# A change to a kernel

A Trainium2 kernel in raw Bass. Each change is traced through the code before it is run; then its result is given, and at the end why.

## The inputs

From the reference program:

~~~python
kernel_name = 'mk_rec_standalone_d1_rec_r8_f6aee1'
~~~

The reference program's inputs, by name, type and shape:

~~~text
r_items: int32 [1024, 50]
r_inputs: int32 [1024, 50]
r_alias_inputs: int32 [1024, 50]
L0_rec_item_features: float32 [12501, 128]
L0_rec_adj_row: int32 [150000]
L0_rec_adj_col: int32 [150000]
L0_rec_adj_val: float32 [150000]
L0_rec_emb: float32 [12501, 128]
L0_rec_w_1: float32 [256, 128]
L0_rec_w_2: float32 [128, 1]
L0_rec_glu1_w: float32 [128, 128]
L0_rec_glu1_b: float32 [128]
L0_rec_glu2_w: float32 [128, 128]
~~~

## The kernel

This version passes the check below. Parts that the changes do not touch are left out, as marked.

~~~python
from contextlib import ExitStack
import numpy as np
import concourse.bass as bass
from concourse import mybir
F32 = mybir.dt.float32
BF16 = mybir.dt.bfloat16
F16 = mybir.dt.float16
I32 = mybir.dt.int32
ALU = mybir.AluOpType
ACT = mybir.ActivationFunctionType
AX = mybir.AxisListType
P = 128
N, D = 12501, 128
E = 150000
EP = 125
EC = E // EP
R = 256
NB = -(-N // R)
NBLK = NB * R // P
FULL, LAST = N // P, N % P
BG = 7
CHUNKS = [240] * 5
assert sum(CHUNKS) == EC and NB % BG == 0
W = 4
RING = 4
# ... lines 26 to 28 left out
ROUND = W * RING
PTURN = PW * PR
K = len(CHUNKS)
assert all(EP * c % P for c in CHUNKS)
TG = [-(-EP * c // P) for c in CHUNKS]
CAPS = [-(-(t + NB - 1) // ROUND) * ROUND for t in TG]
CMAX, CAPMAX = max(CHUNKS), max(CAPS)
TILES = sum(CAPS)
TPAD = TILES + ROUND
TILE0 = [sum(CAPS[:k]) for k in range(K + 1)]
TG0 = [sum(TG[:k]) for k in range(K + 1)]
COL0 = [sum(CHUNKS[:k]) for k in range(K + 1)]
# ... lines 41 to 50 stand in the diff
QT = -(-CAPMAX // P)
B, L = 1024, 50
ST = B // P
OBW = 512
OB = -(-N // OBW)
OG = 5
STAGES = 3
# ... lines 58 to 61 left out
PIECES = 7
# ... lines 63 to 68 left out
def build(nc, x, out):
    ctx = ExitStack()
    with ctx:
        def sb(name, shape, dt):
            return ctx.enter_context(nc.sbuf_tensor(name, shape, dt))
        def sem(name):
            return ctx.enter_context(nc.semaphore(name))
# ... lines 76 to 78 left out
        def view(words, shape, dt, at=None, parts=P):
            start = top[0] if at is None else at
            if at is None:
                top[0] += words
            assert start + words <= WORDS, (start, words)
            v = arena[0:parts, start:start + words]
            if dt is not F32:
                v = v.bitcast(dt)
            names = " ".join("abcd"[:len(shape)])
            sizes = {"abcd"[n]: s for n, s in enumerate(shape)}
            if len(shape) > 1:
                v = v.rearrange(f"p ({names}) -> p {names}", **sizes)
            return v
        ACCW = NBLK * D
        acc = view(ACCW, [ACCW], F32)[:, 0:NBLK * D]
        low = top[0]
        rows = view(CMAX, [CMAX], I32)
        cols = view(CMAX, [CMAX], I32)
        vals = view(CMAX, [CMAX], F32)
# ... lines 98 to 103 left out
        oh = view(CMAX * NB // 2, [NB * CMAX], BF16)
        cnt_at = top[0]
        seen = view(CMAX * NB // 2, [NB * CMAX], F16, at=cnt_at)
        picked = view(BG * CMAX, [BG, CMAX], F32, at=cnt_at + CMAX * NB // 2)
        oht = view(PR * PW * CAPMAX // 2, [PR, PW, CAPMAX], BF16)
        ohq = view(PR * PW * P // 2, [PR, P, PW], BF16)
        ohi = view(PR * PW * 2 * P // 2, [PR, 2 * P, PW], F16)
# ... lines 111 to 116 stand in the diff
        ids_at = kept_at + kept
        top[0] = max(top[0], ids_at + 7 * ST * L)
        sel = view(QT * CAPMAX, [QT, CAPMAX], F32)
        colf = view(QT * P, [QT * P], F32)
        colt = view(QT * P, [QT * P], F32)
        idx_s = view(TG0[K], [TG0[K]], I32)
        row_s = view(TPAD, [TPAD], F32)
        val_s = view(TPAD, [TPAD], F32)
        gath = view(GR * W * D, [GR * W * D], F32)
        hot = view(2 * W * R, [2, W, R], F32)
        total = view(ACCW, [ACCW], F32, at=low)
# ... lines 128 to 130 left out
        items_i, alias_i, inputs_i = (view(ST * L, [ST, L], I32, at=ids_at + n * ST * L) for n in range(3))
# ... lines 132 to 150 left out
        assert turn_at + OG * OBW <= top[0] - (2 * SG * D + 2 * D + 4 * P + L)
        assert max(top[0], layers) <= WORDS
        tiles_i = sb("tiles_i", [P, NB], I32)
        tiles_f = sb("tiles_f", [P, NB], F32)
        tiles_inc = sb("tiles_inc", [P, NB], F32)
        base = sb("base", [P, NB], F32)
        upto = sb("upto", [P, NB], F32)
# ... lines 158 to 167 stand in the diff
        pos = sb("pos", [L, D], F32)
        pos_t = sb("pos_t", [D, L], F32)
        pos_w = sb("pos_w", [D, L], F32)
        n_in, cinv = sb("n_in", [P, ST], F32), sb("cinv", [P, ST], F32)
        row_ss, row_n = sb("row_ss", [P, NBLK], F32), sb("row_n", [P, NBLK], F32)
        ss, root, rsc = sb("ss", [P, 2], F32), sb("root", [P, 2], F32), sb("rsc", [P, 2], F32)
        iota_q = sb("iota_q", [P, P, PW], BF16)
# ... lines 175 to 178 left out
        ident = sb("ident", [P, P], F32)
        below = sb("below", [P, P], F32)
        zero_b = sb("zero_b", [P, P], BF16)
        ones_f = sb("ones_f", [P, P], F32)
# ... lines 183 to 185 left out
        ps_rank = [bank("ps_rank0"), bank("ps_rank1")]
        ps_app = [ctx.enter_context(nc.psum_tensor(f"ps_app{n}", [P, W, R], F32)) for n in range(2)]
        s_rows, s_cols, s_vals = sem("rows_in"), sem("cols_in"), sem("vals_in")
        s_const = sem("constants_made")
        s_cz = sem("constants_cleared")
# ... lines 191 to 194 left out
        s_binof = sem("bin_of_tile")
# ... lines 196 to 198 left out
        s_based = sem("bases_picked")
        s_pickf = sem("picks_summed")
# ... lines 201 to 206 left out
        s_pz = sem("perm_banks_done")
        s_ev = sem("perm_banks_read")
        s_slot = sem("slots_in_table")
        s_colf = sem("columns_placed")
        s_ct, s_ctc = sem("columns_turned"), sem("columns_copied")
        s_dense = sem("columns_dense")
# ... lines 213 to 218 stand in the diff
        s_clear = sem("accumulator_clear")
        s_h1 = sem("layer1_done")
        s_h1w = sem("layer1_stored")
        s_emb = sem("embeddings_in")
        s_out = [sem(f"out_stored{n}") for n in range(STAGES)]
        s_w, s_w2 = sem("weights_in"), sem("weights2_in")
        s_wt, s_wtc = sem("weights_turned"), sem("weights_copied")
        s_sorted = sem("edges_sorted")
        s_ids = sem("session_ids_in")
        s_total = sem("total_begun")
        s_feat = sem("features_in")
# ... lines 230 to 239 left out
        s_seq = [[sem(f"seq{n}_{q}") for q in range(L // GL)] for n in range(2)]
# ... lines 241 to 277 left out
        def wait(eng, s, value):
            if not isinstance(value, int) or value > 0:
                eng.wait_ge(s, value)
# ... lines 281 to 289 left out
        def evacuate_scores(eng, mine, c, j):
# ... lines 291 to 295 left out
            eng.wait_ge(s_sc[b], n)
            eng.wait_ge(s_rsc, 2 * i + par + 1)
            eng.wait_ge(s_free, 2 * OG * i + m + 1)
            dst = stage[(2 * OG * i + m) % STAGES][:, (j % OG) * OBW:(j % OG) * OBW + w]
            scale = rsc[:, par:par + 1]
            if mine:
                ins = eng.activation(dst, ps_score[b][:, 0:w], ACT.Copy, scale=scale)
            else:
                ins = eng.tensor_scalar(dst, ps_score[b][:, 0:w], scale, None, ALU.mult)
            ins.then_inc(s_scev[b], 1)
        units = [c // PW for c in CHUNKS]
        phases = QUADS + [TILES // W]
# ... lines 308 to 331 stand in the diff
                    apply_turn(k, i * TURN, h)
                    if k + 1 < K:
                        for u in range(h * MIX // TURN, (h + 1) * MIX // TURN):
                            perm_turn(k + 1, i * MIX, u)
            loop(eng, rounds - 1, one)
            one(rounds - 1)
            if k + 1 < K:
# ... lines 339 to 383 stand in the diff
                sp.wait_ge(s_comb, q + 1)
                sp.dma_start(comb_v[:, q * w:q * w + w, :],
                             acc[:, q * w * D:(q + 1) * w * D].rearrange("p (b d) -> p b d", d=D)).then_inc(s_combw, 16)
            sp.sem_inc(s_free, STAGES)
            def landed(m):
                sp.wait_ge(s_out[m % STAGES], 16 * (m // STAGES + 1))
                sp.sem_inc(s_free, 1)
            pieces = OB // OG
            for t in range(ST):
                for q in range(pieces):
                    m = t * pieces + q
                    n = OB * (t % 2) + q * OG + OG - 1
                    sp.wait_ge(s_scev[0], OB * (t // 2) + n // 2 + 2)
                    sp.wait_ge(s_scev[1], OB * (t // 2) + (n + 1) // 2 + 1)
# ... lines 398 to 400 left out
                    if m:
                        landed(m - 1)
            landed(ST * pieces - 1)
        @block.gpsimd
        def _(pool):
            kw = dict(allow_small_or_imprecise_dtypes=True)
            pool.iota(iota_q[:], [[1, P], [0, PW]], base=0, channel_multiplier=0, **kw).then_inc(s_const, 1)
# ... lines 408 to 413 stand in the diff
            pool.wait_ge(s_cz, 3)
            pool.affine_select(out=ident[:], in_=ident[:], compare_op=ALU.not_equal, fill=1.0,
                               base=0, pattern=[[-1, P]], channel_multiplier=1).then_inc(s_const, 1)
            pool.affine_select(out=below[:], in_=ones_f[:], compare_op=ALU.is_ge, fill=0.0,
# ... lines 418 to 423 stand in the diff
                e, at = slice(0, EP), bass.ds(i * PTURN + h * PW, PW)
                pool.wait_ge(s_q, i * PR + h + 1)
# ... lines 426 to 447 stand in the diff
                    pool.wait_ge(s_sidx, 2 * i + par + 1)
                    pool.sem_inc(s_cz, 1)
                    for l in range(L):
                        if l % GL == 0:
                            pool.wait_ge(s_used, (2 * i + par) * (L // GL) + l // GL + 1)
                            pool.sem_inc(s_cz, 1)
                        pool.indirect_dma_start(
# ... lines 455 to 461 stand in the diff
            def link(ins):
                steps[0] = steps[0] + 1
                ins.then_inc(s_dve, 1)
                dve.wait_ge(s_dve, steps[0])
            def prep(k):
                c, at = CHUNKS[k], slice(0, CHUNKS[k])
                e = slice(0, EP)
                dve.wait_ge(s_rows, 16 * k + 16)
# ... lines 470 to 472 left out
                dve.wait_ge(s_cols, 16 * k + 16)
# ... lines 474 to 479 left out
                dve.wait_ge(s_vals, 16 * k + 16)
# ... lines 481 to 486 left out
                dve.sem_inc(s_prep, 1)
            def rank_first(k):
                c, e = CHUNKS[k], slice(0, EP)
                oh2, seen2 = (v[e, 0:NB * c].rearrange("p (b c) -> p b c", c=c) for v in (oh, seen))
                prep(k)
                for b in range(NB):
                    ins = dve.tensor_scalar(oh2[:, b, :], binb[e, 0:c], iota_r[e, b:b + 1], None, ALU.is_equal)
                ins.then_inc(s_oh, 1)
                dve.wait_ge(s_oh, k + 1)
                link(dve.tensor_tensor_scan(seen[e, 0:NB * c], ones_f[e, 0:1].to_broadcast([EP, NB * c]),
                                            oh[e, 0:NB * c], 0.0, ALU.mult, ALU.add))
                link(dve.tensor_copy(upto[e, :].unsqueeze(2), seen2[:, :, c - 1:c]))
                dve.tensor_copy(hist[e, 0:1], upto[e, 0:1])
# ... lines 500 to 508 stand in the diff
                link(dve.scalar_tensor_tensor(out=base[:], in0=tiles_inc[:], scalar=-1.0, in1=tiles_f[:],
                                              op0=ALU.add, op1=ALU.subtract))
# ... lines 511 to 516 stand in the diff
                                              op0=ALU.add, op1=ALU.add))
                link(dve.tensor_tensor(past[:], iota_tq[:].unsqueeze(2).to_broadcast([P, QT, NB - 1]),
# ... lines 519 to 525 stand in the diff
                    link(dve.tensor_scalar(sel[:, q, 0:TG[k]], iota_t[:, 0:TG[k]], tile_of[:, q:q + 1], None,
                                           ALU.is_equal))
            def rank_rest(k):
                c, e = CHUNKS[k], slice(0, EP)
                dve.wait_ge(s_row1, k + 1)
                to = slice(TILE0[k], TILE0[k + 1])
                link(dve.tensor_copy(tab[0:1, to], ps_rank[1][0:1, 0:CAPS[k]]))
                link(dve.scalar_tensor_tensor(out=slot_f[0:1, 0:CAPS[k]], in0=ps_rank[1][0:1, 0:CAPS[k]],
# ... lines 534 to 539 stand in the diff
                dve.wait_ge(s_rank, k + 1)
                link(dve.tensor_copy(pk[e, 0:c], ps_rank[0][e, 0:c]))
                link(dve.tensor_scalar(t0[e, 0:c], pk[e, 0:c], 7, None, ALU.arith_shift_right))
                link(dve.tensor_scalar(t1[e, 0:c], pk[e, 0:c], P - 1, None, ALU.bitwise_and))
                dve.scalar_tensor_tensor(out=tf[e, 0:c], in0=t0[e, 0:c], scalar=float(-MID), in1=binb[e, 0:c],
                                         op0=ALU.add, op1=ALU.add)
                link(dve.tensor_copy(qf[e, 0:c], t1[e, 0:c]))
            def make_unit(at0, n, k, made):
# ... lines 548 to 556 left out
                dve.tensor_tensor(ohi[e, n, P:2 * P, :], ohq[e, n], each(hi), ALU.mult).then_inc(s_pd, 1)
# ... lines 558 to 560 left out
            def perm_turn(k, first, u):
# ... lines 562 to 566 left out
            def evacuate(k):
# ... lines 568 to 578 left out
                dve.sem_inc(s_ev, 1)
                dve.wait_ge(s_ct, k + 1)
                dve.tensor_copy(colt, ps_rank[1][:, 0:QT * P]).then_inc(s_ctc, 1)
                dve.wait_ge(s_dense, k + 1)
                dve.tensor_copy(idx_s[:, TG0[k]:TG0[k + 1]], ps_rank[0][:, 0:TG[k]]).then_inc(s_idx, 1)
# ... lines 584 to 590 left out
            def start_apply(k):
                first = TILE0[k] if k < K else 0
                load_bins(first, 0)
                wait(dve, s_hot, mm_base[k])
                for n in range(2):
                    for u in range(W):
                        ins = make_hot(first + n * W + u, n, u)
                    ins.then_inc(s_hot, 1)
            def apply_turn(k, i, h):
                n = h % 2
                t = i * W + ((TILE0[k] if k < K else 0) + h * W)
                done = mm_base[k] * W + ADDED
# ... lines 603 to 605 left out
                dve.wait_ge(s_mm, mm_base[k] + i + h + 1)
                for u in range(W):
                    part = target(k)[:, bass.ds(offs[u], R)]
                    dve.wait_ge(s_acc, done + i * W + h * W + u)
                    ins = dve.tensor_tensor(part, part, ps_app[n][:, u, :], ALU.add)
                    ins.then_inc(s_acc, 1)
# ... lines 612 to 619 left out
            dve.sem_inc(s_acc, ADDED)
            dve.wait_ge(s_const, CONSTS)
# ... lines 622 to 628 left out
            dve.wait_ge(s_clear, CLEARED)
            evacuate(0)
            rank_first(1)
            rank_rest(1)
            for k in range(K):
                start_apply(k)
                if k + 1 < K:
                    start_perm(k + 1)
# ... lines 637 to 643 stand in the diff
            dve.tensor_tensor(total, total, acc, ALU.add).then_inc(s_total, 1)
            dve.wait_ge(s_ids, 48)
            link(dve.tensor_copy(items_f, items_i))
            link(dve.tensor_scalar(wrap, items_f, 0.0, float(N), ALU.is_lt, ALU.mult))
            link(dve.tensor_tensor(items_f, items_f, wrap, ALU.add))
            link(dve.tensor_scalar(items_f, items_f, 0.0, float(N - 1), ALU.max, ALU.min))
# ... lines 650 to 654 left out
            dve.wait_ge(s_total, 1)
            dve.sem_inc(s_sel, 1)
            start_apply(K)
            def select(i):
                dve.wait_ge(s_sel, ST * i + 1)
                for t in range(ST):
                    dve.scalar_tensor_tensor(out=scrap[:, t, :], in0=iota_r[:, 0:L], scalar=alias_f[:, t, bass.ds(i, 1)],
                                             in1=items_f[:, t, :], op0=ALU.is_equal, op1=ALU.mult,
                                             accum_out=idx_f[:, t, bass.ds(i, 1)]).then_inc(s_sel, 1)
# ... lines 664 to 668 left out
            dve.wait_ge(s_hot, mm_base[K + 1])
            dve.wait_ge(s_acc, ADDED + mm_base[K + 1] * W)
            dve.sem_inc(s_l2, 1)
            dve.wait_ge(s_feat, 16 * (PIECES + 1))
            w = NBLK // PIECES * D
            for q in range(PIECES):
                at = slice(q * w, q * w + w)
                dve.scalar_tensor_tensor(out=acc[:, at], in0=total[:, at], scalar=1.0 / 3, in1=acc[:, at],
                                         op0=ALU.mult, op1=ALU.add).then_inc(s_comb, 1)
            def fill_session(t, par):
                dve.tensor_copy(idx50[:, par, :], idx_f[:, t, :] if isinstance(t, int) else
                                idx_f[:, bass.ds(t, 1), :].rearrange("p a l -> p (a l)")).then_inc(s_sidx, 1)
            fill_session(0, 0)
            total3 = total.rearrange("p (b d) -> p b d", d=D)
            dve.sem_inc(s_rss[1], RB)
            def squares(i):
                dve.wait_ge(s_rss[1], RB * i + RB)
                for u in range(RB):
                    b = bass.ds(i * RB + (RA + u), 1)
                    row = total3[:, b, :].rearrange("p a d -> p (a d)")
                    dve.scalar_tensor_tensor(out=square[:, 1, u, :], in0=row, scalar=1.0, in1=row, op0=ALU.mult,
                                             op1=ALU.mult, accum_out=row_ss[:, b]).then_inc(s_rss[1], 1)
            loop(dve, (NBLK - RA) // RB, squares)
            dve.wait_ge(s_combw, 16 * PIECES)
            fill_session(1, 1)
            dve.sem_inc(s_used, 2 * (L // GL))
# ... lines 695 to 698 left out
            def scale_rows(first, count, n, r):
                wait(dve, s_turned, r - 1)
                dve.tensor_tensor(turn_in[:, n, 0:count, :], total3[:, bass.ds(first, count), :],
                                  row_n[:, bass.ds(first, count)].unsqueeze(2).to_broadcast([P, count, D]),
                                  ALU.mult).then_inc(s_scaled, 1)
# ... lines 704 to 710 left out
            def add_places(sums, rows, weights, g, s, before, read, reads):
                l0, wl = SGS[g]
                if g == 0:
                    wait(dve, read, reads)
                else:
                    dve.wait_ge(s, before + g)
                for u in range(wl):
                    if g == 0:
                        ins = dve.tensor_scalar(sums[:, u, :], rows[:, u, :], weights(u), None, ALU.mult)
# ... lines 720 to 728 left out
            def step(t, par, gated, c):
# ... lines 730 to 748 left out
                def gate_input(g):
# ... lines 750 to 753 left out
                    wait(dve, s_bt, (t - 1) * NG + g - 1)
                    dve.tensor_tensor(gate[:, ((1 - par) * NG + g) % 2, 0:wl * P].rearrange("p (l s) -> p l s", s=P),
                                      ps_hid[0][:, 0:wl * P].rearrange("p (l s) -> p l s", s=P),
                                      hs_w.unsqueeze(1).to_broadcast([P, wl, P]), ALU.add).then_inc(s_zin, 1)
# ... lines 758 to 772 left out
                if first:
                    join(hs, s_hsl, t * NG)
                    dve.wait_ge(s_join, t + max(0, t - 1) + 1 if isinstance(t, int) else 2 * t)
                    dve.tensor_tensor(hs[:, 0, :], hs[:, 0, :], hs[:, 1, :], ALU.add).then_inc(s_hsum, 1)
                    dve.wait_ge(s_hsum, t + 1)
                    wait(dve, s_ht, t)
                    dve.tensor_scalar(hs_n, hs[:, 0, :], cinv[:, bass.ds(t, 1)], None, ALU.mult).then_inc(s_hsn, 1)
                if gated:
# ... lines 781 to 784 left out
                    wait(dve, s_sst, t - 1)
                    dve.tensor_tensor(sess_n, sess[:, 0, :], sess[:, 1, :], ALU.add).then_inc(s_sess, 1)
                    dve.wait_ge(s_sess, t)
                    dve.scalar_tensor_tensor(out=sess_sq, in0=sess_n, scalar=1.0, in1=sess_n, op0=ALU.mult,
                                             op1=ALU.mult, accum_out=ss[:, 1 - par:2 - par]).then_inc(s_ss, 1)
                if first and not (isinstance(t, int) and t + 2 > ST):
                    fill_session(t + 2, par)
                if gated:
# ... lines 793 to 798 left out
                    dve.tensor_scalar(r, r, W_K, None, ALU.mult).then_inc(s_rsc, 1)
            dve.sem_inc(s_scev[0], 1)
            session_steps(dve, step)
        @block.tensor
        def _(pe):
            pe.wait_ge(s_const, CONSTS)
            pe.sem_inc(s_pm, PR - AHEAD)
            pe.sem_inc(s_pickf, BG)
# ... lines 807 to 809 left out
            pe.transpose(ps_app[0][:, 1, 0:L], pos[:], ident[0:L, 0:L]).then_inc(s_wt, 1)
# ... lines 811 to 813 left out
            def rank_first(k):
                c, e = CHUNKS[k], slice(0, EP)
                seen2 = seen[e, 0:NB * c].rearrange("p (b c) -> p b c", c=c)
                pe.wait_ge(s_hist, k + 1)
                pe.matmul(ps_rank[1][:, 0:NB], ones_f[e, :], hist[e, :], start=True, stop=True)
                pe.matmul(ps_rank[1][:, NB:2 * NB], below[e, :], hist[e, :], start=True,
                          stop=True).then_inc(s_cum, 1)
                dst = ps_rank[0][e, 0:c]
                pe.matmul(dst, zero_b[:, e], iota_t[:, 0:c], start=True, stop=False, skip_group_check=True)
                for b in range(NB):
                    if b % BG == 0:
                        pe.wait_ge(s_pick, k * (NB // BG) + b // BG + 1)
                    pe.matmul(dst, ident_b[e, e], seen2[:, b, :], start=False, stop=False, skip_group_check=True)
# ... lines 827 to 844 stand in the diff
                if k:
                    pe.wait_ge(s_ev, k)
                for b in (ps_idx, ps_val):
                    pe.matmul(b[:, 0:CAPS[k]], zero_b[:, :], iota_t[:, 0:CAPS[k]], start=True, stop=False,
                              skip_group_check=True)
            def perm_turn(k, i, h):
# ... lines 851 to 855 left out
                for u in range(PW):
# ... lines 857 to 860 left out
                    for m in range(3):
                        ins = pe.matmul(ps_val[:, 0:cap], ohv[0:EP, n, m * P:m * P + P, u], o,
                                        start=False, stop=False, skip_group_check=True)
                ins.then_inc(s_pm, 1)
            def close_banks(k):
                for b in (ps_idx, ps_val):
                    ins = pe.matmul(b[:, 0:CAPS[k]], zero_b[:, :], iota_t[:, 0:CAPS[k]], start=False, stop=True,
                                    skip_group_check=True)
                ins.then_inc(s_pz, 1)
                pe.wait_ge(s_colf, k + 1)
                for q in range(QT):
                    ins = pe.transpose(ps_rank[1][:, q * P:q * P + P], colf[:, q * P:q * P + P], ident[:])
                ins.then_inc(s_ct, 1)
                pe.wait_ge(s_ctc, k + 1)
                for q in range(QT):
                    ins = pe.matmul(ps_rank[0][:, 0:TG[k]], colt[:, q * P:q * P + P], sel[:, q, 0:TG[k]],
# ... lines 877 to 893 stand in the diff
                        ins = pe.matmul(ps_app[b][:, u, r * P:r * P + P], hot[:, b, u, r * P:r * P + P],
# ... lines 895 to 911 stand in the diff
                for q in range(rounds * TURN, QUADS[k]):
                    apply_quad(K + k, 0, q)
            def turn_rows(count, n, r):
                pe.wait_ge(s_scaled, r + 1)
                wait(pe, s_norm, r - 1)
                for b in range(count):
                    ins = pe.transpose(ps_turn[n][:, b * P:b * P + P], turn_in[:, n, b, :], ident[:])
                ins.then_inc(s_turned, 1)
# ... lines 920 to 932 left out
            def step(t, par, gated, c):
                first = not (isinstance(t, int) and t >= ST)
                half = t // 2 if isinstance(t, int) else c[0] + 1
                def turn(g):
                    l0, wl = SGS[g]
                    n = (par * NG + g) % 2
                    wait(pe, s_seqt, t * NG + g - 1)
                    for l in range(l0, l0 + wl):
                        if l % GL == 0:
                            pe.wait_ge(s_seq[par][l // GL], (half + 1) * (16 * GL))
                        ins = pe.transpose(ps_turn[n][:, (l - l0) * P:(l - l0 + 1) * P], seq[par][:, l, :], ident[:])
                    ins.then_inc(s_tr, 1)
                def hidden(g):
                    l0, wl = SGS[g]
                    pe.wait_ge(s_seqt, t * NG + g + 1)
                    wait(pe, s_tanh, t * NG + g)
                    pe.matmul(ps_hid[1][:, 0:wl * P], w1b[:], seq_t[:, (par * NG + g) % 2, 0:wl * P],
                              start=True, stop=True).then_inc(s_m1, 1)
                def gate_input(g):
                    l0, wl = SGS[g]
                    pe.wait_ge(s_tanh, (t - 1) * NG + g + 1)
                    wait(pe, s_zin, (t - 1) * NG + g)
                    pe.matmul(ps_hid[0][:, 0:wl * P], g1_t[:], nh[:, l0 * P:(l0 + wl) * P], start=True,
                              stop=True).then_inc(s_z, 1)
                def weigh(g):
# ... lines 958 to 962 left out
                    for l in range(l0, l0 + wl):
                        ins = pe.matmul(ps_beta[g % 2][:, l:l + 1], gate[:, n, (l - l0) * P:(l - l0 + 1) * P], w2[:],
                                        start=True, stop=True)
                    ins.then_inc(s_bt, 1)
                for g in range(NG):
# ... lines 968 to 976 left out
                    if c and g == 0:
                        pe.wait_ge(s_sess, t - 1)
                        pe.transpose(ps_sess, sess_n, ident[:]).then_inc(s_sst, 1)
                    if gated and g == 0:
                        pe.wait_ge(s_hsn, t)
                        pe.transpose(ps_mean, hs_n, ident[:]).then_inc(s_ht, 1)
# ... lines 983 to 993 left out
                    weigh(NG - 1)
            session_steps(pe, step)
        @block.scalar
        def _(act):
            def rank(k):
# ... lines 999 to 1004 stand in the diff
                        b = bass.ds(i * BG + u, 1)
                        act.activation(picked[e, u, 0:c], oh2[:, b, :].rearrange("p a c -> p (a c)"), ACT.Copy,
                                       scale=base[e, b]).then_inc(s_based, 1)
                loop(act, NB // BG, pick_bases)
            def perm_turn(k, i, h):
                n, e = h, slice(0, EP)
                act.wait_ge(s_q, unit_base[k] + i * PR + h + 1)
                for u in range(PW):
                    at = bass.ds(i * PTURN + h * PW + u, 1)
                    for m, v in enumerate((v1, v2, v3)):
                        if k == 0 and m == 0:
                            continue
                        ins = act.activation(ohv[e, n, m * P:m * P + P, u], ohq[e, n, :, u], ACT.Copy,
                                             scale=v[e, at])
                ins.then_inc(s_pa, 1)
            act.wait_ge(s_wt, 1)
            act.activation(g1_t[:], ps_app[0][:, 0, 0:P], ACT.Copy).then_inc(s_wtc, 1)
            act.activation(g2_t[:], ps_app[0][:, 0, P:2 * P], ACT.Copy).then_inc(s_wtc, 1)
            act.activation(pos_t[:], ps_app[0][:, 1, 0:L], ACT.Copy).then_inc(s_wtc, 1)
            act.wait_ge(s_wt, 2)
            act.activation(pos_w[:], ps_app[0][:, 1, L:2 * L], ACT.Copy).then_inc(s_wtc, 1)
# ... lines 1026 to 1031 stand in the diff
            def squares(i):
                act.wait_ge(s_rss[0], RB * i + RB)
                for u in range(RB):
                    b = bass.ds(i * RB + u, 1)
                    act.activation(square[:, 0, u, :], total3[:, b, :].rearrange("p a d -> p (a d)"), ACT.Square,
                                   accum_out=row_ss[:, b]).then_inc(s_rss[0], 1)
            loop(act, RA // RB, squares)
            act.wait_ge(s_rss[0], RB + RA)
            act.wait_ge(s_rss[1], RB + NBLK - RA)
# ... lines 1041 to 1047 left out
            def step(t, par, gated, c):
                first = not (isinstance(t, int) and t >= ST)
                def hidden(g):
                    l0, wl = SGS[g]
                    act.wait_ge(s_m1, t * NG + g + 1)
                    for l in range(l0, l0 + wl):
                        ins = act.activation(nh[:, l * P:l * P + P], ps_hid[1][:, (l - l0) * P:(l - l0 + 1) * P],
                                             ACT.Tanh, bias=pos_w[:, L - 1 - l:L - l])
                    ins.then_inc(s_tanh, 1)
                def copy(g):
# ... lines 1058 to 1060 left out
                    wait(act, s_m1, t * NG + g - 1)
# ... lines 1062 to 1095 left out
            act.sem_inc(s_scev[1], 1)
# ... lines 1097 to 1113 left out
~~~

## The check

Each version is built for the chip and then run in the instruction-level simulator with its race detector on. The run must end, and the outputs must be finite and agree with the reference within bounds. A version can fail by a data race, a semaphore race, a deadlock, NaN or inf, wrong values, a read of memory that it has not written, or a refusal by the build. The simulator fills memory that was never written with NaN and refuses most reads of bytes that still belong to an earlier tile.

## Change 1, to the kernel above

~~~diff
--- before.py
+++ after.py
@@ -41,10 +41,10 @@
 GR = 16
 TURN = 16
 MIX = 20
-KEEP = 4
 GROUPS = [-(-t // W) for t in TG]
 SLOT0 = [sum(GROUPS[:k]) % GR for k in range(K)]
 QUADS = [c // W for c in CAPS]
+GPAD = -(-max(GROUPS) // 4) * 4
 MID = CAPMAX // 2
 LO = 11
 COLBITS = 14
@@ -111,6 +111,7 @@
         ohv = view(PR * PW * 3 * P // 2, [PR, 3 * P, PW], BF16)
         slot_f = view(CAPMAX, [CAPMAX], F32, at=cnt_at)
         slot_i = view(CAPMAX, [CAPMAX], I32, at=cnt_at + CAPMAX)
+        land_i, free_i = (view(CAPMAX, [CAPMAX], I32, at=cnt_at + n * CAPMAX) for n in (2, 3))
         word_at, part_at = cnt_at, cnt_at + CAPMAX
         top[0] = max(top[0], cnt_at + CMAX * NB // 2 + BG * CMAX)
         kept_at, kept = low + ACCW, (2 * ST + 2) * L
@@ -158,10 +159,14 @@
         hist = sb("hist", [P, NB], F32)
         past = sb("past", [P, QT, NB - 1], F32)
         bin_of = sb("bin_of", [P, QT], F32)
-        bin_at = sb("bin_at", [P, QT], F32)
+        bin_at = sb("bin_at", [P, QT + 1], F32)
+        last_of = sb("last_of", [P, 1], F32)
+        iota_g = sb("iota_g", [P, 1], F32)
         tile_of = sb("tile_of", [P, QT], F32)
         tab = sb("tab", [1, TPAD], I32)
         tab_s = sb("tab_s", [1, TPAD], I32)
+        tab_l = sb("tab_l", [1, TILES // W], I32)
+        tab_f = sb("tab_f", [1, K * GPAD], I32)
         idx50 = sb("idx50", [P, 2, L], I32)
         w1a, w1b, g1, g2, g1_t, g2_t = (sb(n, [P, P], F32) for n in ("w1a", "w1b", "g1", "g2", "g1_t", "g2_t"))
         w2, gb = sb("w2", [P, 1], F32), sb("gb", [P, 1], F32)
@@ -213,6 +218,7 @@
         s_idx = sem("indices_made")
         s_prep = sem("chunk_read")
         s_g = [sem(f"gathered{n}") for n in range(GR)]
+        s_land = [sem(f"groups_landed{n}") for n in range(2)]
         s_hot = sem("rows_onehot")
         s_mm = sem("tile_products")
         s_acc = sem("tiles_added")
@@ -308,24 +314,21 @@
         mm_base = [sum(phases[:n]) for n in range(K + 2)]
         unit_base = [sum(units[:n]) for n in range(K + 1)]
         pass_quads = [sum((QUADS * 2)[:n]) for n in range(2 * K + 1)]
-        g_before, g_free = [], []
-        g_count, g_last = [0] * GR, [0] * GR
+        ring_use, in_slot, landed = [], [None] * GR, [0] * GR
         for n in range(2 * K):
             k = n % K
-            g_before.append(list(g_count))
-            g_free.append([])
+            ring_use.append([])
             for g in range(GROUPS[k]):
                 s = (SLOT0[k] + g) % GR
-                g_free[n].append(g_last[s])
-                q = min((W * g + W - 1 + NB - 1) // W, QUADS[k] - 1) if g < GROUPS[k] - 1 else QUADS[k] - 1
-                g_last[s] = pass_quads[n] + q + 1
-                g_count[s] += 16 * min(W, TG[k] - W * g)
+                landed[s] += 16 * min(W, TG[k] - W * g)
+                ring_use[n].append((s, landed[s], in_slot[s]))
+                in_slot[s] = (n, g)
         block = ctx.enter_context(nc.Block())
         def loop(eng, count, body, start=0):
             if count > start:
                 with eng.Fori(start, count) as i:
                     body(i)
-        def merged(eng, k, apply_turn, perm_turn, finish, rank_first, rank_rest):
+        def merged(eng, k, apply_turn, perm_turn, finish, rank_first, rank_group, rank_rest):
             rounds = min(TG[k] // W // TURN, CHUNKS[k + 1] // PW // MIX) if k + 1 < K else TG[k] // W // TURN
             def one(i):
                 for h in range(TURN):
@@ -339,45 +342,38 @@
                 for u in range(rounds * MIX, CHUNKS[k + 1] // PW):
                     perm_turn(k + 1, 0, u)
                 finish(k + 1)
+            groups = NB // BG
             for q in range(rounds * TURN, QUADS[k]):
-                if q == QUADS[k] - KEEP and k + 2 < K:
-                    rank_first(k + 2)
+                if k + 2 < K and q >= QUADS[k] - groups:
+                    if q == QUADS[k] - groups:
+                        rank_first(k + 2)
+                    rank_group(k + 2, q - QUADS[k] + groups)
                 apply_turn(k, 0, q)
             if k + 2 < K:
                 rank_rest(k + 2)
+        def load_edges(eng, k):
+            c, at = CHUNKS[k], slice(COL0[k], COL0[k + 1])
+            wait(eng, s_prep, k)
+            for dst, src, s in ((rows, "row", s_rows), (cols, "col", s_cols), (vals, "val", s_vals)):
+                eng.dma_start(dst[0:EP, 0:c], x[src].rearrange("(p j) -> p j", p=EP)[:, at]).then_inc(s, 16)
         @block.sync
         def _(sp):
-            def load_edges(k):
-                c, at = CHUNKS[k], slice(COL0[k], COL0[k + 1])
-                wait(sp, s_prep, k)
-                for dst, src, s in ((rows, "row", s_rows), (cols, "col", s_cols), (vals, "val", s_vals)):
-                    sp.dma_start(dst[0:EP, 0:c], x[src].rearrange("(p j) -> p j", p=EP)[:, at]).then_inc(s, 16)
-            load_edges(0)
+            load_edges(sp, 0)
             for t, src in ((w1a, x["w1"][0:P, :]), (w1b, x["w1"][P:2 * P, :]), (g1, x["g1"]), (g2, x["g2"]),
                            (pos, x["emb"][0:L, :]), (w2, x["w2"])):
                 sp.dma_start(t[:], src).then_inc(s_w, 16)
             sp.dma_start(gb[:], x["gb"].rearrange("(p a) -> p a", a=1)).then_inc(s_w, 16)
-            for k in range(1, K):
-                load_edges(k)
-            def load_table(dst, src, s, k):
-                v = dst.rearrange("p (b d) -> p b d", d=D)
-                w = NBLK // PIECES
-                for q in range(PIECES):
-                    b = slice(q * w, min(q * w + w, FULL))
-                    sp.wait_ge(s_mm, mm_base[k] + RING * q + 1)
-                    sp.dma_start(v[:, b, :], src[b.start * P:b.stop * P, :].rearrange("(b p) d -> p b d",
-                                                                                      p=P)).then_inc(s, 16)
-                sp.dma_start(v[0:LAST, FULL, :], src[FULL * P:N, :]).then_inc(s, 16)
-            sp.wait_ge(s_sorted, 1)
-            load_table(total, x["emb"], s_emb, K - 1)
-            for dst, src in ((items_i, "items"), (alias_i, "alias"), (inputs_i, "inputs")):
-                sp.dma_start(dst, x[src].rearrange("(t p) l -> p t l", p=P)).then_inc(s_ids, 16)
+            def count_landed(n):
+                for s, count, before in ring_use[n]:
+                    sp.wait_ge(s_g[s], count)
+                    sp.sem_inc(s_land[n // K], 1)
+            for n in range(K):
+                count_landed(n)
             sp.wait_ge(s_h1, 1)
             sp.dma_start(h1.rearrange("(b p) d -> p b d", p=P),
                          acc.rearrange("p (b d) -> p b d", d=D)).then_inc(s_h1w, 16)
-            sp.wait_ge(s_h1w, 16)
-            sp.wait_ge(s_total, 1)
-            load_table(acc, x["feat"], s_feat, K)
+            for n in range(K, 2 * K):
+                count_landed(n)
             comb_v = comb.rearrange("(b p) d -> p b d", p=P)
             for q in range(PIECES):
                 w = NBLK // PIECES
@@ -408,6 +404,7 @@
             pool.iota(iota_t[:], [[1, CAPMAX]], base=-MID, channel_multiplier=0, **kw).then_inc(s_const, 1)
             pool.iota(iota_r[:], [[1, R]], base=0, channel_multiplier=0, **kw).then_inc(s_const, 1)
             pool.iota(iota_tq[:], [[P, QT]], base=0, channel_multiplier=1, **kw).then_inc(s_const, 1)
+            pool.iota(iota_g[:], [[0, 1]], base=W - 1, channel_multiplier=W, **kw).then_inc(s_const, 1)
             pool.memset(ones_f[:], 1.0).then_inc(s_cz, 1)
             pool.memset(zero_b[:], 0.0).then_inc(s_cz, 1)
             pool.memset(ident[:], 0.0).then_inc(s_cz, 1)
@@ -418,6 +415,8 @@
                                base=-1, pattern=[[1, P]], channel_multiplier=-1).then_inc(s_const, 1)
             pool.memset(tab[:], 0).then_inc(s_const, 1)
             pool.memset(tab_s[:], 0).then_inc(s_const, 1)
+            pool.memset(tab_l[:], 1).then_inc(s_const, 1)
+            pool.memset(tab_f[:], 1).then_inc(s_const, 1)
             for v in (colf, row_s, val_s, acc):
                 pool.memset(v, 0.0).then_inc(s_clear, 1)
             def perm_turn(i, h):
@@ -426,22 +425,34 @@
                 pool.tensor_tensor(ohv[e, h, 0:P, :], ohq[e, h], v1[e, at].unsqueeze(1).to_broadcast([EP, P, PW]),
                                    ALU.mult).then_inc(s_pp, 1)
             loop(pool, CHUNKS[0] // PTURN, lambda i: [perm_turn(i, h) for h in range(PR)])
+            free = [[pool.alloc_register(f"free_{h}_{u}") for u in range(4)] for h in range(2)]
+            loads = 0
             for n in range(2 * K):
                 k = n % K
                 table = x["emb"] if n < K else h1
                 if n < K:
                     pool.wait_ge(s_idx, k + 1)
+                    pool.wait_ge(s_slot, k + 1)
                 if n == K:
                     pool.wait_ge(s_h1w, 16)
-                for t in range(TG[k]):
-                    g, slot = t // W, (SLOT0[k] + t // W) % GR
-                    if t % W == 0:
-                        wait(pool, s_mm, g_free[n][g])
-                    at = (slot * W + t % W) * D
-                    pool.indirect_dma_start(
-                        out=gath[:, at:at + D], out_offset=None, in_=table[:, :],
-                        in_offset=bass.IndirectOffsetOnAxis(ap=idx_s[:, TG0[k] + t:TG0[k] + t + 1], axis=0),
-                    ).then_inc(s_g[slot], 16)
+                for g, (slot, count, before) in enumerate(ring_use[n]):
+                    if before is not None:
+                        m, b = before
+                        if b == GROUPS[m % K] - 1:
+                            pool.wait_ge(s_mm, pass_quads[m + 1])
+                        else:
+                            if b % 4 == 0 or g == 0:
+                                loads += 1
+                                at = m % K * GPAD + b - b % 4
+                                pool.load(free[loads % 2], tab_f[0:1, at:at + 4])
+                            done = pool.snap(free[loads % 2][b % 4], min_val=1, max_val=pass_quads[K])
+                            pool.wait_ge(s_mm, done + pass_quads[m // K * K])
+                    for t in range(W * g, min(W * g + W, TG[k])):
+                        at = (slot * W + t % W) * D
+                        pool.indirect_dma_start(
+                            out=gath[:, at:at + D], out_offset=None, in_=table[:, :],
+                            in_offset=bass.IndirectOffsetOnAxis(ap=idx_s[:, TG0[k] + t:TG0[k] + t + 1], axis=0),
+                        ).then_inc(s_g[slot], 16)
             pool.wait_ge(s_combw, 16 * PIECES)
             with pool.Fori(0, ST // 2) as i:
                 for par in range(2):
@@ -455,7 +466,7 @@
                             out=seq[par][:, l, :], out_offset=None, in_=comb[:, :],
                             in_offset=bass.IndirectOffsetOnAxis(ap=idx50[:, par, l:l + 1], axis=0),
                         ).then_inc(s_seq[par][l // GL], 16)
-        CONSTS, CLEARED, ADDED = 8, 4, 9
+        CONSTS, CLEARED, ADDED = 11, 4, 9
         @block.vector
         def _(dve):
             steps = [0]
@@ -500,9 +511,11 @@
                 link(dve.tensor_tensor(hist[e, 1:NB], upto[e, 1:NB], upto[e, 0:NB - 1], ALU.subtract))
                 dve.sem_inc(s_hist, 1)
                 link(dve.tensor_tensor(upto[e, :], hist[e, :], upto[e, :], ALU.subtract))
-                for g in range(NB // BG):
+                def pick(g):
                     at = slice(g * BG * c, (g + 1) * BG * c)
                     dve.tensor_tensor(seen[e, at], seen[e, at], oh[e, at], ALU.mult).then_inc(s_pick, 1)
+                for g in range(2):
+                    pick(g)
                 dve.wait_ge(s_cum, k + 1)
                 link(dve.tensor_copy(tiles_f[:], ps_rank[1][:, 0:NB]))
                 link(dve.tensor_tensor_scan(tiles_inc[:], ones_f[:, 0:NB], tiles_f[:], 0.0, ALU.mult, ALU.add))
@@ -511,6 +524,8 @@
                 link(dve.tensor_tensor(base[e, :], base[e, :], ps_rank[1][e, NB:2 * NB], ALU.add))
                 link(dve.tensor_tensor(base[e, :], base[e, :], upto[e, :], ALU.add))
                 dve.sem_inc(s_base, 1)
+                for g in range(2, NB // BG):
+                    pick(g)
                 link(dve.tensor_copy(tiles_i[:], tiles_inc[:]))
                 link(dve.tensor_scalar(tiles_i[:], tiles_i[:], 7, None, ALU.arith_shift_right))
                 link(dve.scalar_tensor_tensor(out=tiles_inc[:], in0=tiles_i[:], scalar=1.0, in1=iota_r[:, 0:NB],
@@ -519,7 +534,12 @@
                                        tiles_inc[:, 0:NB - 1].unsqueeze(1).to_broadcast([P, QT, NB - 1]),
                                        ALU.is_ge))
                 link(dve.tensor_reduce(bin_of[:], past[:], AX.X, ALU.add))
-                dve.tensor_scalar(bin_at[:], bin_of[:], float(R), None, ALU.mult).then_inc(s_binof, 1)
+                link(dve.tensor_copy(tiles_f[:], tiles_i[:]))
+                link(dve.scalar_tensor_tensor(out=past[:, 0, :], in0=tiles_f[:, 0:NB - 1], scalar=iota_g[:, 0:1],
+                                              in1=ones_f[:, 0:NB - 1], op0=ALU.is_le, op1=ALU.mult,
+                                              accum_out=last_of[:]))
+                dve.tensor_tensor(bin_at[:, QT:QT + 1], last_of[:], iota_g[:], ALU.add)
+                dve.tensor_scalar(bin_at[:, 0:QT], bin_of[:], float(R), None, ALU.mult).then_inc(s_binof, 1)
                 link(dve.scalar_tensor_tensor(out=tile_of[:], in0=iota_tq[:], scalar=float(-MID), in1=bin_of[:],
                                               op0=ALU.add, op1=ALU.subtract))
                 for q in range(QT):
@@ -534,6 +554,15 @@
                                               scalar=-1.0 / R, in1=iota_t[0:1, 0:CAPS[k]], op0=ALU.mult, op1=ALU.add))
                 link(dve.tensor_scalar(slot_i[0:1, 0:CAPS[k]], slot_f[0:1, 0:CAPS[k]], float(TG[k] - 1 - MID),
                                        float(MID + W * SLOT0[k]), ALU.min, ALU.add))
+                quads, groups = slice(TILE0[k] // W, TILE0[k + 1] // W), GROUPS[k]
+                link(dve.tensor_scalar(land_i[0:1, 0:QUADS[k]], slot_i[0:1, W - 1:CAPS[k]:W], 2, None,
+                                       ALU.arith_shift_right))
+                dve.tensor_scalar(tab_l[0:1, quads], land_i[0:1, 0:QUADS[k]],
+                                  float(1 - SLOT0[k] + sum(GROUPS[:k])), None, ALU.add)
+                link(dve.tensor_copy(free_i[0:1, 0:groups], ps_rank[1][0:1, QT * P:QT * P + groups]))
+                link(dve.tensor_scalar(free_i[0:1, 0:groups], free_i[0:1, 0:groups], 2, None, ALU.arith_shift_right))
+                dve.tensor_scalar(tab_f[0:1, k * GPAD:k * GPAD + groups], free_i[0:1, 0:groups],
+                                  float(1 + pass_quads[k]), None, ALU.add)
                 link(dve.tensor_scalar(slot_i[0:1, 0:CAPS[k]], slot_i[0:1, 0:CAPS[k]], GR * W - 1, None,
                                        ALU.bitwise_and))
                 dve.tensor_scalar(tab_s[0:1, to], slot_i[0:1, 0:CAPS[k]], float(D), None, ALU.mult).then_inc(s_slot, 1)
@@ -637,7 +666,7 @@
                 else:
                     link(dve.memset(total[:, FULL * D:NBLK * D], 0.0))
                     dve.sem_inc(s_sorted, 1)
-                merged(dve, k, apply_turn, perm_turn, evacuate, rank_first, rank_rest)
+                merged(dve, k, apply_turn, perm_turn, evacuate, rank_first, lambda k, g: None, rank_rest)
             dve.wait_ge(s_acc, ADDED + mm_base[K] * W)
             dve.sem_inc(s_h1, 1)
             dve.wait_ge(s_emb, 16 * (PIECES + 1))
@@ -827,18 +856,20 @@
                 pe.wait_ge(s_binof, k + 1)
                 for q in range(-(-CAPS[k] // P)):
                     w = min(P, CAPS[k] - q * P)
-                    ins = pe.matmul(ps_rank[1][0:1, q * P:q * P + w], bin_at[:, q:q + 1], ident[:, 0:w],
-                                    start=True, stop=True)
+                    pe.matmul(ps_rank[1][0:1, q * P:q * P + w], bin_at[:, q:q + 1], ident[:, 0:w],
+                              start=True, stop=True)
+                ins = pe.matmul(ps_rank[1][0:1, QT * P:QT * P + GROUPS[k]], bin_at[:, QT:QT + 1],
+                                ident[:, 0:GROUPS[k]], start=True, stop=True)
                 ins.then_inc(s_row1, 1)
+            def add_bases(k, g):
+                c, e = CHUNKS[k], slice(0, EP)
+                for u in range(BG):
+                    pe.wait_ge(s_based, k * NB + g * BG + u + 1)
+                    pe.matmul(ps_rank[0][e, 0:c], ident[e, e], picked[e, u, 0:c], start=False, stop=False,
+                              skip_group_check=True).then_inc(s_pickf, 1)
             def rank_rest(k):
                 c, e = CHUNKS[k], slice(0, EP)
                 dst = ps_rank[0][e, 0:c]
-                def add_bases(i):
-                    for u in range(BG):
-                        pe.wait_ge(s_based, k * NB + i * BG + u + 1)
-                        pe.matmul(dst, ident[e, e], picked[e, u, 0:c], start=False, stop=False,
-                                  skip_group_check=True).then_inc(s_pickf, 1)
-                loop(pe, NB // BG, add_bases)
                 pe.matmul(dst, zero_b[:, e], iota_t[:, 0:c], start=False, stop=True,
                           skip_group_check=True).then_inc(s_rank, 1)
             def open_banks(k):
@@ -877,17 +908,17 @@
                                     start=q == 0, stop=q == QT - 1)
                 ins.then_inc(s_dense, 1)
             slots = [[pe.alloc_register(f"slot_{h}_{u}") for u in range(W)] for h in range(2)]
+            lands = [[pe.alloc_register(f"land_{h}_{u}") for u in range(4)] for h in range(2)]
             def apply_quad(n, i, h):
                 k, b = n % K, h % 2
                 ph = min(n, K)
                 at = pass_quads[n] - mm_base[ph]
                 pe.load(slots[b], tab_s[0:1, bass.ds(i * W + (TILE0[k] + h * W), W)])
                 offs = [pe.snap(r, min_val=0, max_val=(GR * W - 1) * D) for r in slots[b]]
+                if h % 4 == 0:
+                    pe.load(lands[h // 4 % 2], tab_l[0:1, bass.ds(i + (TILE0[k] // W + h), 4)])
                 pe.wait_ge(s_hot, mm_base[ph] + at + i + h + 1)
-                if h < GROUPS[k]:
-                    slot = (SLOT0[k] + h) % GR
-                    got = 16 * sum(min(W, TG[k] - W * g) for g in range(h % GR, h + 1, GR))
-                    pe.wait_ge(s_g[slot], g_before[n][slot] + got + i * (W * 16 // TURN))
+                pe.wait_ge(s_land[n // K], pe.snap(lands[h // 4 % 2][h % 4], min_val=1, max_val=sum(GROUPS)))
                 pe.wait_ge(s_acc, ADDED + (mm_base[ph] + at + i + h - 1) * W)
                 for u in range(W):
                     for r in range(R // P):
@@ -895,17 +926,19 @@
                                         gath[:, bass.ds(offs[u], D)], start=True, stop=True)
                 ins.then_inc(s_mm, 1)
             rank_first(0)
+            loop(pe, NB // BG, lambda g: add_bases(0, g))
             rank_rest(0)
             open_banks(0)
             loop(pe, CHUNKS[0] // PTURN, lambda i: [perm_turn(0, i * PR, h) for h in range(PR)])
             close_banks(0)
             rank_first(1)
+            loop(pe, NB // BG, lambda g: add_bases(1, g))
             rank_rest(1)
             for k in range(K):
                 if k + 1 < K:
                     open_banks(k + 1)
                 pe.wait_ge(s_slot, k + 1)
-                merged(pe, k, apply_quad, perm_turn, close_banks, rank_first, rank_rest)
+                merged(pe, k, apply_quad, perm_turn, close_banks, rank_first, add_bases, rank_rest)
             for k in range(K):
                 rounds = TG[k] // W // TURN
                 loop(pe, rounds, lambda i: [apply_quad(K + k, i * TURN, h) for h in range(TURN)])
@@ -999,6 +1032,8 @@
                 c, e = CHUNKS[k], slice(0, EP)
                 oh2 = oh[e, 0:NB * c].rearrange("p (b c) -> p b c", c=c)
                 act.wait_ge(s_base, k + 1)
+                if k + 1 < K:
+                    load_edges(act, k + 1)
                 def pick_bases(i):
                     for u in range(BG):
                         act.wait_ge(s_pickf, k * NB + i * BG + u + 1)
@@ -1026,6 +1061,22 @@
             for k in range(K):
                 rank(k)
                 loop(act, CHUNKS[k] // PTURN, lambda i: [perm_turn(k, i, h) for h in range(PR)])
+            def load_table(dst, src, s, k):
+                v = dst.rearrange("p (b d) -> p b d", d=D)
+                w = NBLK // PIECES
+                for q in range(PIECES):
+                    b = slice(q * w, min(q * w + w, FULL))
+                    act.wait_ge(s_mm, mm_base[k] + RING * q + 1)
+                    act.dma_start(v[:, b, :], src[b.start * P:b.stop * P, :].rearrange("(b p) d -> p b d",
+                                                                                       p=P)).then_inc(s, 16)
+                act.dma_start(v[0:LAST, FULL, :], src[FULL * P:N, :]).then_inc(s, 16)
+            act.wait_ge(s_sorted, 1)
+            load_table(total, x["emb"], s_emb, K - 1)
+            for dst, src in ((items_i, "items"), (alias_i, "alias"), (inputs_i, "inputs")):
+                act.dma_start(dst, x[src].rearrange("(t p) l -> p t l", p=P)).then_inc(s_ids, 16)
+            act.wait_ge(s_h1w, 16)
+            act.wait_ge(s_total, 1)
+            load_table(acc, x["feat"], s_feat, K)
             act.wait_ge(s_l2, 1)
             total3 = total.rearrange("p (b d) -> p b d", d=D)
             act.sem_inc(s_rss[0], RB)
~~~

### Trace

1. Hunks in order:
- Constants: `KEEP` goes, `GPAD` comes.
- Arena: `land_i`, `free_i` at `cnt_at` + 2 and 3 `CAPMAX`.
- SBUF: `bin_at` gains a column; `last_of`, `iota_g`, `tab_l`, `tab_f` are new.
- Semaphores: `s_land[2]`.
- `ring_use` replaces `g_before`/`g_free`.
- `merged` gains `rank_group`; ranking starts 7 quads before the end.
- `load_edges` for chunks 1 and up and `load_table` move from SP to ACT; SP counts landed groups.
- Pool: one iota, two memsets, register waits on `s_mm`; `CONSTS` 8 to 11.
- DVE: picks split 2 + 5; `last_of`, `tab_l`, `tab_f` computed.
- PE: an extra row in `ps_rank[1]`, `add_bases` split out, `s_land` waits.

2. Numbers. NB = 49, NBLK = 98, TG = 235, CAPS = ceil(283/16)*16 = 288, QUADS = 72, GROUPS = 59, GPAD = 60, TILES = 1440, QT = 3. `tab_l` has 360 words, `tab_f` 300. New standalone SBUF is about 2.6 KiB per partition; the total cannot be formed, since the line giving `WORDS` is left out.

3. Constants count. The added increments of `s_const` are `iota_g`, `tab_l`, `tab_f`: three, and 8 + 3 = 11. DVE waits `CONSTS` before writing either table, so the memsets precede the DVE writes.

4. Is `tab_l` the right group? `slot_f` is tile − MID; after min and add, `slot_i` = min(tile, 234) + 4*SLOT0. The strided read `W - 1:CAPS[k]:W` gives 72 entries, 3, 7, ..., 287. Shifted by 2 this is group + SLOT0, and the immediate 1 − SLOT0 + sum(GROUPS[:k]) makes it the number of groups landed in the pass. Quad 0 of chunk 0 with tile 3 in its last slot gives 1. Slots 283 to 287 clamp to tile 234, group 58, value 59. Tiles rise along the slots, so the last slot names the latest group.

5. Is `last_of` the last use of a group? Bin b's last slot is `(cum[b] >> 7) + b`, since `tiles_inc` = tiles_i + 1 + b. Tile t therefore appears last at t + #{b < 48: tiles_i[b] <= t}. The code copies `tiles_i` to `tiles_f`, compares `is_le` with `iota_g` = 4g + 3 over 48 columns, accumulates, and adds `iota_g`. That is the formula. Shifted by 2, plus 1 + `pass_quads[k]`, it is the required `s_mm`. Group 57: t = 231, at most 279, quad 69, inside the pass. Group 58 would use t = 235, but the Pool waits for `pass_quads[m + 1]` there.

6. PSUM and operands. The new matmul writes `ps_rank[1][0:1, 384:443]`, within 512 fp32 columns, from a [128,1] stationary and `ident[:, 0:59]`. `bin_at[:, QT]` is written just before the instruction that increments `s_binof` on the same DVE queue, which the Trainium skill gives as strict FIFO, and the input `last_of` is linked. The `hist` column followed by `s_hist` has the same form, with a later linked instruction. DVE reads the row after `s_row1`; the next PE writes to that bank wait for `s_colf` or `s_hist`, both later DVE events.

7. Does `land_i`/`free_i` overwrite live `seen`? Four times 288 is 1152 words, and `seen` has 5880; `picked` starts after it. DVE writes after `s_row1`, and the PE's `seen2` matmuls precede the row matmuls. PE matmuls complete in program order by the Trainium skill's TensorE page, so `seen` is dead. The still unread `picked` is not touched.

8. Register reload on the Pool. Could a register hold the wrong four entries? n = 0, g = 16 has before (0,0): load. n = 1, g = 0 has (0,43): loaded by `g == 0`, base 40. At b = 44 it reloads; b = 58 takes the static wait; then b = 0 of the new chunk reloads. Pass 2 breaks the sequence: SLOT0[0] = 0 while pass 1 ended on slot 6. n = 5, g = 0 to 6 have b = 52 to 58, and g = 7 has b = 43 with no reload. Register 3 then holds entry 59, the memset 1, so this wait is too weak by itself. But g = 6 just waited `s_mm >= pass_quads[5]` = 360 on the same queue, so every pass-1 quad is done. Entry 59 is initialised and meets `min_val=1`. The slip is harmless.

9. Who fills the table before the Pool loads it? `pool.wait_ge(s_slot, k + 1)` opens each n below K, and the later n come after all of these waits; m <= n, so its row is written. `tab_s` carries the increment after `tab_f` and a linked instruction. For pass 2, `done + pass_quads[m // K * K]` adds 360, which matches.

10. `s_g` and `s_land`. SP waits 64 per full group (48 for the last of 3 tiles) cumulatively per slot, then increments. Can the next group's DMAs on that slot start earlier? They need `s_mm` from a quad using the old group, which needed `s_land`, which needed that very count. So only one group's increments are outstanding. Pass 2 has its own semaphore starting at 0.

11. Deadlock over the ring: quad q needs group g; g needs the last quad of g − 16. Four slots span at most two groups and tiles are monotone, so that quad is before q. Across chunks, `s_slot` (`rank_rest(k)`) and `s_idx` (`evacuate(k)`) both come before `merged(k)` needs the data.

12. PE `lands`: loads at h = 0, 4, 8, 12, and at 48, 52, ..., 68 in the tail when rounds = 3 (any rounds*16 is a multiple of 4). The last load ends at 288 + 72 = 360, in bounds. `s_slot` is awaited before `merged`.

13. Interleaved ranking. At q = 65 DVE has finished turn 64, for which PE had issued quad 64. PE waits `s_hist`, gives `s_cum`, then waits picks; DVE makes two picks, takes `s_cum`, gives `s_base`, then the other five and `s_binof`. No circular wait. `add_bases` runs for q = 65 to 71, seven times, on `s_based` 1 to 49 of the chunk; the open group stays in `ps_rank[0]`, apart from `ps_app`.

14. ACT DMAs. `load_edges(act, k + 1)` waits `s_prep >= k + 1`, given in `prep(k)` before `s_base`; it is already met. Chunk 2's load is issued in `rank(1)`, before DVE's `rank_first(2)`. The tables keep `s_sorted`, `s_mm`, `s_h1w`, `s_total`. ACT's following printed wait is `s_l2`, later than all of these, and DVE's `s_emb` and `s_feat` counts are unchanged. Pool keeps its own `s_h1w` wait after SP loses its one.

15. Weighing. No printed line yields a fault. The riskiest new access is the gather into `gath` under the register wait, above all the stale register at n = 5, g = 7; the preceding wait for `pass_quads[5]` closes it. Residual risk is in left-out lines: space, the register supply, and any other use of `KEEP`. The forecast is a pass.

Verdict before the run: it passes the check (chance of passing: 82 in 100).

### Result

The version was refused by the build.

~~~text
loaded_wait: it waits on a semaphore against a value that is loaded from memory and that nothing bounds; a chip waits for ever on a negative one: load it with value_load(min_val=, max_val=), which asserts them, or wait against max(value, 0): ['PE_PE_land_0_0_snap_37009', 'PE_PE_land_0_0_snap_37723', 'PE_PE_land_0_0_snap_38423', 'PE_PE_land_0_0_snap_39013', 'PE_PE_land_0_0_snap_39613', 'PE_PE_land_0_0_snap_39983', 'PE_PE_land_0_0_snap_4035
~~~

## Trying a fix

The build refuses waits whose threshold is read from memory without an enforced bound; the printed list, cut at its end, names snapshots of register `land_0_0`. In `apply_quad`, `pe.load` fills `lands` from `tab_l`, and `pe.wait_ge(s_land[n // K], pe.snap(...))` waits on the result. The added `min_val=1` and `max_val` on `snap` were evidently not accepted as a bound, although the computed counts are 1 to 295. The old wait used host-computed counts. The Pool has the same form: `free` is loaded from `tab_f`, snapped as `done`, and used in the `s_mm` wait, likely in the cut part. One repair that the message names is to assert the bounds at the load. `value_load` on each exact entry does that at both places and keeps the early-release scheme.

~~~diff
--- before.py
+++ after.py
@@ -426,6 +426,4 @@
                                    ALU.mult).then_inc(s_pp, 1)
             loop(pool, CHUNKS[0] // PTURN, lambda i: [perm_turn(i, h) for h in range(PR)])
-            free = [[pool.alloc_register(f"free_{h}_{u}") for u in range(4)] for h in range(2)]
-            loads = 0
             for n in range(2 * K):
                 k = n % K
@@ -442,9 +440,6 @@
                             pool.wait_ge(s_mm, pass_quads[m + 1])
                         else:
-                            if b % 4 == 0 or g == 0:
-                                loads += 1
-                                at = m % K * GPAD + b - b % 4
-                                pool.load(free[loads % 2], tab_f[0:1, at:at + 4])
-                            done = pool.snap(free[loads % 2][b % 4], min_val=1, max_val=pass_quads[K])
+                            at = m % K * GPAD + b
+                            done = pool.value_load(tab_f[0:1, at:at + 1], min_val=1, max_val=pass_quads[K])
                             pool.wait_ge(s_mm, done + pass_quads[m // K * K])
                     for t in range(W * g, min(W * g + W, TG[k])):
@@ -909,5 +904,4 @@
                 ins.then_inc(s_dense, 1)
             slots = [[pe.alloc_register(f"slot_{h}_{u}") for u in range(W)] for h in range(2)]
-            lands = [[pe.alloc_register(f"land_{h}_{u}") for u in range(4)] for h in range(2)]
             def apply_quad(n, i, h):
                 k, b = n % K, h % 2
@@ -916,8 +910,8 @@
                 pe.load(slots[b], tab_s[0:1, bass.ds(i * W + (TILE0[k] + h * W), W)])
                 offs = [pe.snap(r, min_val=0, max_val=(GR * W - 1) * D) for r in slots[b]]
-                if h % 4 == 0:
-                    pe.load(lands[h // 4 % 2], tab_l[0:1, bass.ds(i + (TILE0[k] // W + h), 4)])
+                land = pe.value_load(tab_l[0:1, bass.ds(i + (TILE0[k] // W + h), 1)], min_val=1,
+                                     max_val=sum(GROUPS))
                 pe.wait_ge(s_hot, mm_base[ph] + at + i + h + 1)
-                pe.wait_ge(s_land[n // K], pe.snap(lands[h // 4 % 2][h % 4], min_val=1, max_val=sum(GROUPS)))
+                pe.wait_ge(s_land[n // K], land)
                 pe.wait_ge(s_acc, ADDED + (mm_base[ph] + at + i + h - 1) * W)
                 for u in range(W):
~~~

Both loaded thresholds now carry asserted bounds, 1 to 295 for `tab_l` and 1 to 360 for `tab_f`, and each wait reads its own entry, which also removes the stale entry at n = 5, g = 7. `s_slot` still orders every read after its write. The risks are the register supply under many single-word loads, the form of the `value_load` call, and a race that the refusal hid. A pass is more likely than not. Chance of passing: 70 in 100.

The patched version passed the check.

The run confirms that both loaded waits now meet the build's rule and that the whole check passes; the patched version was not run on a chip. The patch cures the fault, with the bounds asserted at the load. By the printed code the computed thresholds were already positive, so what it adds is the enforcement that the build asks for, not a repair of a wrong value. It keeps the entries of `tab_l` and `tab_f` as thresholds; only the wait at n = 5, g = 7 now reads another entry, its own, and the wait before it already covered that one. It gives up the four-word loads of `tab_l` and `tab_f` for one word per wait. The Pool hunks were not tested alone, so their need is not proven.

## Why change 1 failed

The rule comes from the build: a semaphore wait may take a loaded threshold only if something enforces that it is not negative, since a wait on a negative one never ends. A range written on `snap` was not enough here. Before the change the PE and Pool waits took constants, plus the loop index inside loops, and the loaded `slots` served only as addresses, so no wait came under the rule.

On a chip. The build refuses this version, so no program exists and nothing reaches a chip.

The trace in hindsight. The forecast was wrong. Step 12 examined the `lands` registers only for load positions and the end of the table, "288 + 72 = 360, in bounds". Step 8 took the Pool's memset table entry 59 as good because it "meets `min_val=1`". Neither asked whether `min_val` and `max_val` on `snap` make a loaded value a legal wait operand, and no other step did. Step 15 was therefore wrong in saying "No printed line yields a fault" and in placing the residual risk in left-out lines: the refused load, snap and wait are all printed.

The counts in steps 4, 5, 8 and 12 agree with the printed code. The patched version keeps the table values as thresholds, without the stale read of step 8, and passes.

To carry over. When a change turns a semaphore wait on constants into one against a value loaded from memory, check what enforces that the value is not negative; in this case `min_val` on `snap` after a plain `load` was not accepted, and `value_load` with both bounds was. The message also names a wait against `max(value, 0)`, which was not tried here.
